# First version of a hand-synchronised kernel for gated quantised attention plus a gated linear layer, with five concurrent engine programs

A Trainium2 kernel in raw Bass, reviewed for correctness before it was run.

## The reference

~~~python
import numpy as np
import jax
import jax.numpy as jnp
def _softmax(x, axis=-1):
    return jax.nn.softmax(x, axis=axis)
def _gelu(x):
    return jax.nn.gelu(x, approximate=True)
def _silu(x):
    return jax.nn.silu(x)
def _sigmoid(x):
    return jax.nn.sigmoid(x)
def _layernorm(x, axis=-1, eps=1e-05):
    m = jnp.mean(x, axis=axis, keepdims=True)
    v = jnp.var(x, axis=axis, keepdims=True)
    return (x - m) / jnp.sqrt(v + eps)
def _scatter_add(tgt, idx, src, axis=0):
    return tgt.at[idx].add(src)
def _segment_sum(src, seg, n):
    return jax.ops.segment_sum(src, seg, n)
kernel_name = 'mk_flamingo_gated_d1_seqx_r4_43e1e3'
def setup_inputs(seed: int=0):
    np.random.seed(seed)
    _w = jnp.asarray
    def _rec_inputs():
        import jax
        import jax.numpy as jnp
        _rk = jax.random.key(seed)
        x = -0.000125 + 0.9999 * jax.random.normal(jax.random.fold_in(_rk, 1), (2, 512, 1024), jnp.float32)
        _lenS = 512 - jax.random.randint(jax.random.fold_in(_rk, 7), (2,), 0, max(1, 512 // 4) + 1, jnp.int32)
        _lenS2 = 1024 - jax.random.randint(jax.random.fold_in(_rk, 8), (2,), 0, max(1, 1024 // 4) + 1, jnp.int32)
        _ctx_4096P = jax.random.normal(jax.random.fold_in(_rk, 11), (2, 16, 1024), jnp.float32)
        _ctx_4096c = jax.random.dirichlet(jax.random.fold_in(_rk, 511), 0.3 * jnp.ones((16,), jnp.float32), (2, 1024))
        _ctx_4096t = jnp.einsum('bsk,bkd->bsd', _ctx_4096c, _ctx_4096P)
        _ctx_4096t = _ctx_4096t * jax.lax.rsqrt(jnp.mean(jnp.square(_ctx_4096t)) + 1e-12) * 0.953939
        ctx_4096 = -5.72187e-05 + 0.999849 * (_ctx_4096t + 0.3 * jax.random.normal(jax.random.fold_in(_rk, 611), (2, 1024, 1024), jnp.float32))
        _g = jax.random.normal(jax.random.fold_in(_rk, 9001), (2, 1), jnp.float32)
        _g = jnp.sign(_g) * jnp.maximum(jnp.abs(_g), 1.0) + (_g == 0) * 1.0
        g_xattn = _g[0]
        g_ffn = _g[1]
        return (x, ctx_4096, g_xattn, g_ffn)
    x, ctx_4096, g_xattn, g_ffn = _rec_inputs()
    def _L0_xattn_setup():
        import jax, jax.numpy as jnp
        import numpy as np
        QMIN = 0.0
        QMAX = 255.0
        def fake_quant(x, scale, zp):
            s = scale.reshape(())
            z = zp.reshape(())
            q = jnp.clip(jnp.round(x / s + z), QMIN, QMAX)
            return (q - z) * s
        key = jax.random.key(seed)
        k1, k2 = jax.random.split(key)
        B, M, K, N = (4, 512, 1024, 1024)
        x1 = jax.random.normal(k1, (B, M, K), dtype=jnp.float32)
        x2 = jax.random.normal(k2, (B, K, N), dtype=jnp.float32)
        x1_scale = jnp.full((1,), 8.0 / 255.0, dtype=jnp.float32)
        x1_zp = jnp.full((1,), 128.0, dtype=jnp.float32)
        x2_scale = jnp.full((1,), 8.0 / 255.0, dtype=jnp.float32)
        x2_zp = jnp.full((1,), 128.0, dtype=jnp.float32)
        return {'x1': x1, 'x2': x2, 'x1_scale': x1_scale, 'x1_zp': x1_zp, 'x2_scale': x2_scale, 'x2_zp': x2_zp}
    _L0_xattn_all = _L0_xattn_setup()
    _L0_xattn_in = {k: v for k, v in _L0_xattn_all.items() if k in ('x1_scale', 'x1_zp', 'x2_scale', 'x2_zp')}
    del _L0_xattn_all
    def _L0_ffn_setup():
        import jax, jax.numpy as jnp
        import numpy as np
        def _simulate_fp8_e4m3(w):
            return w.astype(jnp.float8_e4m3fn).astype(jnp.float32)
        key = jax.random.key(seed)
        k_x, k_w, k_s, k_b = jax.random.split(key, 4)
        B, S, D_in, D_out = (4, 512, 1024, 1024)
        x = jax.random.normal(k_x, (B, S, D_in), dtype=jnp.bfloat16)
        w_real = jax.random.normal(k_w, (D_out, D_in), dtype=jnp.float32) * 0.02
        weight_scale = jnp.array([0.001], dtype=jnp.float32)
        weight = _simulate_fp8_e4m3(w_real / weight_scale)
        bias = jax.random.normal(k_b, (D_out,), dtype=jnp.float32) * 0.02
        return {'x': x, 'weight': weight, 'weight_scale': weight_scale, 'bias': bias}
    _L0_ffn_all = _L0_ffn_setup()
    _L0_ffn_in = {k: v for k, v in _L0_ffn_all.items() if k in ('weight', 'weight_scale', 'bias')}
    del _L0_ffn_all
    return {'x': x, 'ctx_4096': ctx_4096, 'g_xattn': g_xattn, 'g_ffn': g_ffn, 'L0_xattn_x1_scale': _L0_xattn_in['x1_scale'], 'L0_xattn_x1_zp': _L0_xattn_in['x1_zp'], 'L0_xattn_x2_scale': _L0_xattn_in['x2_scale'], 'L0_xattn_x2_zp': _L0_xattn_in['x2_zp'], 'L0_ffn_weight': _L0_ffn_in['weight'], 'L0_ffn_weight_scale': _L0_ffn_in['weight_scale'], 'L0_ffn_bias': _L0_ffn_in['bias']}
def reference(x, ctx_4096, g_xattn, g_ffn, L0_xattn_x1_scale, L0_xattn_x1_zp, L0_xattn_x2_scale, L0_xattn_x2_zp, L0_ffn_weight, L0_ffn_weight_scale, L0_ffn_bias):
    import jax
    import jax.numpy as jnp
    def _L0_xattn_ref(x1, x2, x1_scale, x1_zp, x2_scale, x2_zp):
        import jax, jax.numpy as jnp
        import numpy as np
        QMIN = 0.0
        QMAX = 255.0
        def fake_quant(x, scale, zp):
            s = scale.reshape(())
            z = zp.reshape(())
            q = jnp.clip(jnp.round(x / s + z), QMIN, QMAX)
            return (q - z) * s
        q1 = fake_quant(x1, x1_scale, x1_zp)
        q2 = fake_quant(x2, x2_scale, x2_zp)
        return jnp.matmul(q1, q2)
    def _L0_ffn_ref(x, weight, weight_scale, bias):
        import jax, jax.numpy as jnp
        import numpy as np
        def _simulate_fp8_e4m3(w):
            return w.astype(jnp.float8_e4m3fn).astype(jnp.float32)
        out_dtype = x.dtype
        w_deq = (weight * weight_scale).astype(out_dtype)
        out = jnp.einsum('bsi,oi->bso', x, w_deq)
        out = out + bias.astype(out_dtype)
        return out.astype(out_dtype)
    x = x + jnp.tanh(g_xattn[0]) * _L0_xattn_ref(_layernorm(x, axis=-1), ctx_4096, L0_xattn_x1_scale, L0_xattn_x1_zp, L0_xattn_x2_scale, L0_xattn_x2_zp)
    x = x + jnp.tanh(g_ffn[0]) * _L0_ffn_ref(_layernorm(x, axis=-1), L0_ffn_weight, L0_ffn_weight_scale, L0_ffn_bias)
    return x
_drawn_inputs = setup_inputs
def setup_inputs(seed=0):
    import zlib
    import numpy as np
    out = dict(_drawn_inputs(seed))
    spreads = {}
    factors = {'L0_ffn_bias': 64.0}
    for name, (base, spread) in spreads.items():
        noise = np.random.default_rng([zlib.crc32(name.encode()), seed]).standard_normal(out[name].shape)
        drawn = base * np.exp(spread * noise) if base else spread * noise
        out[name] = jnp.asarray(drawn.astype(out[name].dtype))
    for name, factor in factors.items():
        out[name] = (out[name] * factor).astype(out[name].dtype)
    return out
~~~

## The kernel

A first version; none has passed the check yet.

The kernel computes both gated residual steps for eight 128-row tiles while keeping all of `y` in SBUF. It fake-quantises the layer-normed rows and the context to exact integers with the `MAGIC` rounding constant, multiplies them in bf16, and folds scales and tanh gates into `cA` and `cB`. The second layer norm is lifted by 2^10 and split into fp16 high and low parts so that two fp16 matmuls give near-fp32 precision. The second batch's loads and preparation are interleaved by hand with the first batch's feed-forward work, using counting semaphores.

~~~python
import concourse.bass as bass
from concourse import mybir
from contextlib import ExitStack
def gated_quant_matmul_ffn_kernel(nc, x, ctx_kv, w_t, bias, params, out):
    fp32, bf16, fp16 = mybir.dt.float32, mybir.dt.bfloat16, mybir.dt.float16
    ALU = mybir.AluOpType
    ACT = mybir.ActivationFunctionType
    P = 128
    BATCH, SEQ, D = x.shape
    KT = D // P
    TPB = SEQ // P
    NT = BATCH * TPB
    HB = 512
    NH = D // HB
    EPS = 1e-5
    MAGIC = 1.5 * 2.0 ** 23
    LIFT = 2.0 ** 10
    x_rows = x.rearrange("b (t p) d -> (b t) p d", p=P)
    out_rows = out.rearrange("b (t p) d -> (b t) p d", p=P)
    ctx_rows = ctx_kv.rearrange("b (k p) n -> b k p n", p=P)
    w_rows = w_t.rearrange("(k p) n -> k p n", p=P)
    stack = ExitStack()
    with stack:
        def sb(name, shape, dt):
            return stack.enter_context(nc.sbuf_tensor(name, shape, dt))
        def pb(name):
            return stack.enter_context(nc.psum_tensor(name, [P, D], fp32))
        def sem(name):
            return stack.enter_context(nc.semaphore(name))
        y = sb("y", [P, NT, D], fp32)
        xr = sb("xr", [P, 2, D], fp32)
        norm = sb("norm", [P, 2, D], fp32)
        ctx_raw = sb("ctx_raw", [P, KT, D], fp32)
        w_raw = sb("w_raw", [P, KT, D], fp32)
        ctx_q = sb("ctx_q", [P, KT, D], bf16)
        w16 = sb("w16", [P, KT, D], fp16)
        aT = sb("aT", [P, NT, KT, P], bf16)
        n_hi = sb("n_hi", [P, KT, P], fp16)
        n_lo = sb("n_lo", [P, KT, P], fp16)
        biasg = sb("biasg", [P, D], fp32)
        ident = sb("ident", [P, P], fp32)
        par = sb("par", [P, 7], fp32)
        th = sb("th", [P, 2], fp32)
        inv = sb("inv", [P, 2], fp32)
        ninv1 = sb("ninv1", [P, 1], fp32)
        zM = sb("zM", [P, 2], fp32)
        nzM1 = sb("nzM1", [P, 1], fp32)
        ss = sb("ss", [P, 1], fp32)
        cA = sb("cA", [P, 1], fp32)
        cB = sb("cB", [P, 1], fp32)
        neghalf = sb("neghalf", [P, 1], fp32)
        stat = sb("stat", [P, 2, NT, NH, 6], fp32)
        mv = sb("mv", [P, 2, NT, 2], fp32)
        ve = sb("ve", [P, 2, NT], fp32)
        rstd = sb("rstd", [P, 2, NT], fp32)
        coef = sb("coef", [P, 2, NT, 3], fp32)
        bank_a, bank_b, bank_t0, bank_t1 = pb("bank_a"), pb("bank_b"), pb("bank_t0"), pb("bank_t1")
        params_in, bias_in = sem("params_in"), sem("bias_in")
        x_in = [sem(f"x_in{i}") for i in range(TPB)]
        ctx_in = [sem(f"ctx_in{i}") for i in range(KT)]
        w_in = [sem(f"w_in{i}") for i in range(KT)]
        out_written = sem("out_written")
        ident_ready, zero_ready, half_ready = sem("ident_ready"), sem("zero_ready"), sem("half_ready")
        tanh_ready, par_chain, par_ready = sem("tanh_ready"), sem("par_chain"), sem("par_ready")
        bias_ready = sem("bias_ready")
        x_stat, x_mv, x_coef, x_relu, x_round = sem("x_stat"), sem("x_mv"), sem("x_coef"), sem("x_relu"), sem("x_round")
        x_T, aT_ready = sem("x_T"), sem("aT_ready")
        ctx_relu, ctx_round, ctx_ready = sem("ctx_relu"), sem("ctx_round"), sem("ctx_ready")
        w_ready = sem("w_ready")
        att_done, y_sum, y_stat, y_mv, y_coef = sem("att_done"), sem("y_sum"), sem("y_stat"), sem("y_mv"), sem("y_coef")
        norm_ready, y_T, hi_ready, lo_ready = sem("norm_ready"), sem("y_T"), sem("hi_ready"), sem("lo_ready")
        yb_ready, ffn_done, out_ready = sem("yb_ready"), sem("ffn_done"), sem("out_ready")
        pool_step = sem("pool_step")
        block = stack.enter_context(nc.Block())
        @block.sync
        def _(sp):
            sp.dma_start(par[:, :], params).then_inc(params_in, 16)
            for t in range(TPB):
                sp.dma_start(y[:, t, :], x_rows[t]).then_inc(x_in[t], 16)
            for k in range(KT):
                sp.dma_start(ctx_raw[:, k, :], ctx_rows[0, k]).then_inc(ctx_in[k], 16)
            sp.dma_start(biasg[:, :], bias.broadcast_to([P, D])).then_inc(bias_in, 16)
            for k in range(KT):
                sp.dma_start(w_raw[:, k, :], w_rows[k]).then_inc(w_in[k], 16)
            for t in range(TPB):
                sp.dma_start(y[:, TPB + t, :], x_rows[TPB + t]).then_inc(x_in[t], 16)
            for k in range(KT):
                sp.wait_ge(ctx_ready, k + 1)
                sp.dma_start(ctx_raw[:, k, :], ctx_rows[1, k]).then_inc(ctx_in[k], 16)
            for t in range(NT):
                for h in range(NH):
                    sp.wait_ge(out_ready, NH * t + h + 1)
                    sp.dma_start(out_rows[t][:, h * HB:(h + 1) * HB],
                                 y[:, t, h * HB:(h + 1) * HB]).then_inc(out_written, 16)
            sp.wait_ge(out_written, 16 * NT * NH)
        @block.gpsimd
        def _(pool):
            nc.gpsimd.memset(neghalf[:, :], -0.5).then_inc(half_ready, 1)
            nc.gpsimd.memset(ident[:, :], 0.0).then_inc(zero_ready, 1)
            pool.wait_ge(zero_ready, 1)
            nc.gpsimd.affine_select(out=ident[:, :], in_=ident[:, :], compare_op=ALU.not_equal, fill=1.0, base=0,
                                    pattern=[[-1, P]], channel_multiplier=1).then_inc(ident_ready, 1)
            steps = [0]
            def step(ins):
                steps[0] += 1
                ins.then_inc(pool_step, 1)
                pool.wait_ge(pool_step, steps[0])
            def coefficients(ln, t):
                c = coef[:, ln, t, :]
                unit = inv[:, 0:1] if ln == 0 else LIFT
                nunit = ninv1[:, :] if ln == 0 else -LIFT
                zero = par[:, 4:5] if ln == 0 else 0.0
                step(nc.gpsimd.tensor_scalar(ve[:, ln, t:t + 1], mv[:, ln, t, 1:2], EPS, None, ALU.add))
                step(nc.gpsimd.tensor_tensor(rstd[:, ln, t:t + 1], ve[:, ln, t:t + 1], neghalf[:, :], ALU.pow))
                nc.gpsimd.tensor_scalar(c[:, 0:1], rstd[:, ln, t:t + 1], unit, None, ALU.mult)
                step(nc.gpsimd.tensor_scalar(c[:, 1:2], rstd[:, ln, t:t + 1], nunit, None, ALU.mult))
                nc.gpsimd.tensor_scalar(c[:, 2:3], mv[:, ln, t, 0:1], c[:, 1:2], zero, ALU.mult,
                                        ALU.add).then_inc(x_coef if ln == 0 else y_coef, 1)
            def x_coefficients(t):
                pool.wait_ge(x_mv, t + 1)
                coefficients(0, t)
            def y_coefficients(t):
                pool.wait_ge(y_mv, t + 1)
                coefficients(1, t)
            def add_bias(t):
                pool.wait_ge(norm_ready, t + 1)
                nc.gpsimd.tensor_tensor(y[:, t, :], y[:, t, :], biasg[:, :], ALU.add).then_inc(yb_ready, 1)
            pool.wait_ge(half_ready, 1)
            pool.wait_ge(par_ready, 1)
            for t in range(TPB):
                x_coefficients(t)
            y_coefficients(0)
            for t in range(TPB):
                x_coefficients(TPB + t)
            pool.wait_ge(bias_ready, 1)
            for t in range(NT):
                if t + 1 < NT:
                    y_coefficients(t + 1)
                add_bias(t)
        @block.scalar
        def _(act):
            act.wait_ge(params_in, 16)
            nc.scalar.activation(th[:, :], par[:, 0:2], ACT.Tanh).then_inc(tanh_ready, 1)
            def quantise_x(t):
                act.wait_ge(x_coef, t + 1)
                if t >= 2:
                    act.wait_ge(x_T, t - 1)
                nc.scalar.activation(xr[:, t % 2, :], y[:, t, :], ACT.Relu, bias=coef[:, 0, t, 2:3],
                                     scale=coef[:, 0, t, 0:1]).then_inc(x_relu, 1)
            def keep_x(t):
                act.wait_ge(x_T, t + 1)
                src = (bank_t0, bank_t1)[t % 2] if t < TPB else bank_t1
                nc.scalar.activation(aT[:, t, :, :].rearrange("p k m -> p (k m)"), src[:, :], ACT.Identity,
                                     bias=nzM1[:, :]).then_inc(aT_ready, 1)
            def quantise_ctx(b, k):
                act.wait_ge(ctx_in[k], 16 * (b + 1))
                nc.scalar.activation(ctx_raw[:, k, :], ctx_raw[:, k, :], ACT.Relu, bias=par[:, 5:6],
                                     scale=inv[:, 1:2]).then_inc(ctx_relu, 1)
            def normalise(t):
                act.wait_ge(y_coef, t + 1)
                if t >= 2:
                    act.wait_ge(y_T, t - 1)
                nc.scalar.activation(norm[:, t % 2, :], y[:, t, :], ACT.Identity, bias=coef[:, 1, t, 2:3],
                                     scale=coef[:, 1, t, 0:1]).then_inc(norm_ready, 1)
            def keep_high(t):
                act.wait_ge(y_T, t + 1)
                for h in range(NH):
                    nc.scalar.copy(n_hi[:, h * 4:h * 4 + 4, :].rearrange("p k m -> p (k m)"),
                                   bank_t0[:, h * HB:(h + 1) * HB]).then_inc(hi_ready, 1)
            act.wait_ge(par_ready, 1)
            quantise_x(0)
            quantise_x(1)
            for t in range(TPB):
                keep_x(t)
                if t + 2 < TPB:
                    quantise_x(t + 2)
                if t >= 2:
                    quantise_ctx(0, t - 2)
            for k in range(2, KT):
                quantise_ctx(0, k)
            normalise(0)
            keep_high(0)
            quantise_x(4)
            quantise_x(5)
            normalise(1)
            keep_x(4)
            quantise_x(6)
            keep_x(5)
            quantise_x(7)
            keep_high(1)
            quantise_ctx(1, 0)
            quantise_ctx(1, 1)
            normalise(2)
            keep_x(6)
            keep_x(7)
            quantise_ctx(1, 2)
            quantise_ctx(1, 3)
            keep_high(2)
            quantise_ctx(1, 4)
            quantise_ctx(1, 5)
            normalise(3)
            quantise_ctx(1, 6)
            quantise_ctx(1, 7)
            keep_high(3)
            for t in range(TPB, NT):
                normalise(t)
                keep_high(t)
        @block.vector
        def _(dve):
            dve.wait_ge(params_in, 16)
            nc.vector.reciprocal(inv[:, :], par[:, 2:4]).then_inc(par_chain, 1)
            nc.vector.tensor_scalar(zM[:, :], par[:, 4:6], MAGIC, None, ALU.add)
            nc.vector.tensor_scalar(nzM1[:, :], par[:, 4:5], -1.0, -MAGIC, ALU.mult, ALU.add)
            nc.vector.tensor_tensor(ss[:, :], par[:, 2:3], par[:, 3:4], ALU.mult).then_inc(par_chain, 1)
            dve.wait_ge(par_chain, 2)
            dve.wait_ge(tanh_ready, 1)
            nc.vector.tensor_scalar(ninv1[:, :], inv[:, 0:1], -1.0, None, ALU.mult)
            nc.vector.tensor_tensor(cA[:, :], ss[:, :], th[:, 0:1], ALU.mult)
            nc.vector.tensor_scalar(cB[:, :], th[:, 1:2], par[:, 6:7], 1.0 / LIFT, ALU.mult,
                                    ALU.mult).then_inc(par_ready, 1)
            def x_statistics(t):
                b, i = divmod(t, TPB)
                dve.wait_ge(x_in[i], 16 * (b + 1))
                for h in range(NH):
                    nc.vector.bn_stats(stat[:, 0, t, h, :], y[:, t, h * HB:(h + 1) * HB]).then_inc(x_stat, 1)
                dve.wait_ge(x_stat, NH * (t + 1))
                nc.vector.bn_aggr(mv[:, 0, t, :], stat[:, 0, t, :, :].rearrange("p h s -> p (h s)")).then_inc(x_mv, 1)
            def round_x(t):
                dve.wait_ge(x_relu, t + 1)
                nc.vector.tensor_scalar(xr[:, t % 2, :], xr[:, t % 2, :], 255.0, MAGIC, ALU.min,
                                        ALU.add).then_inc(x_round, 1)
            def round_ctx(b, k):
                dve.wait_ge(ctx_relu, KT * b + k + 1)
                nc.vector.tensor_scalar(ctx_raw[:, k, :], ctx_raw[:, k, :], 255.0, MAGIC, ALU.min,
                                        ALU.add).then_inc(ctx_round, 1)
            def keep_ctx(b, k):
                dve.wait_ge(ctx_round, KT * b + k + 1)
                if b == 1:
                    dve.wait_ge(att_done, TPB)
                nc.vector.tensor_scalar(ctx_q[:, k, :], ctx_raw[:, k, :], zM[:, 1:2], None,
                                        ALU.subtract).then_inc(ctx_ready, 1)
            def cast_w(k):
                dve.wait_ge(w_in[k], 16)
                nc.vector.tensor_copy(w16[:, k, :], w_raw[:, k, :]).then_inc(w_ready, 1)
            def att_bank(t):
                return (bank_t0, bank_b, bank_t1, bank_a)[t] if t < TPB else bank_a
            def add_attention(t):
                dve.wait_ge(att_done, t + 1)
                for h in range(NH):
                    cols = slice(h * HB, (h + 1) * HB)
                    nc.vector.scalar_tensor_tensor(out=y[:, t, cols], in0=att_bank(t)[:, cols], scalar=cA[:, 0:1],
                                                   in1=y[:, t, cols], op0=ALU.mult, op1=ALU.add).then_inc(y_sum, 1)
            def y_statistics(t):
                for h in range(NH):
                    dve.wait_ge(y_sum, NH * t + h + 1)
                    nc.vector.bn_stats(stat[:, 1, t, h, :], y[:, t, h * HB:(h + 1) * HB]).then_inc(y_stat, 1)
                dve.wait_ge(y_stat, NH * (t + 1))
                nc.vector.bn_aggr(mv[:, 1, t, :], stat[:, 1, t, :, :].rearrange("p h s -> p (h s)")).then_inc(y_mv, 1)
            def keep_low(t):
                for h in range(NH):
                    dve.wait_ge(hi_ready, NH * t + h + 1)
                    nc.vector.tensor_tensor(n_lo[:, h * 4:h * 4 + 4, :].rearrange("p k m -> p (k m)"),
                                            bank_t0[:, h * HB:(h + 1) * HB],
                                            n_hi[:, h * 4:h * 4 + 4, :].rearrange("p k m -> p (k m)"),
                                            ALU.subtract).then_inc(lo_ready, 1)
            def add_ffn(t):
                dve.wait_ge(yb_ready, t + 1)
                for h in range(NH):
                    cols = slice(h * HB, (h + 1) * HB)
                    dve.wait_ge(ffn_done, NH * t + h + 1)
                    nc.vector.scalar_tensor_tensor(out=y[:, t, cols], in0=bank_b[:, cols], scalar=cB[:, 0:1],
                                                   in1=y[:, t, cols], op0=ALU.mult, op1=ALU.add).then_inc(out_ready, 1)
            x_statistics(0)
            x_statistics(1)
            round_x(0)
            x_statistics(2)
            round_x(1)
            x_statistics(3)
            round_x(2)
            round_x(3)
            for k in range(KT):
                round_ctx(0, k)
                if k > 0:
                    keep_ctx(0, k - 1)
            keep_ctx(0, KT - 1)
            dve.wait_ge(bias_in, 16)
            nc.vector.tensor_scalar(biasg[:, :], biasg[:, :], th[:, 1:2], None, ALU.mult).then_inc(bias_ready, 1)
            cast_w(0)
            cast_w(1)
            add_attention(0)
            y_statistics(0)
            add_attention(1)
            cast_w(2)
            cast_w(3)
            cast_w(4)
            keep_low(0)
            cast_w(5)
            cast_w(6)
            cast_w(7)
            add_attention(2)
            add_attention(3)
            x_statistics(4)
            x_statistics(5)
            y_statistics(1)
            round_x(4)
            x_statistics(6)
            round_x(5)
            x_statistics(7)
            y_statistics(2)
            round_x(6)
            round_x(7)
            add_ffn(0)
            keep_low(1)
            round_ctx(1, 0)
            round_ctx(1, 1)
            keep_ctx(1, 0)
            round_ctx(1, 2)
            keep_ctx(1, 1)
            y_statistics(3)
            round_ctx(1, 3)
            keep_ctx(1, 2)
            add_ffn(1)
            keep_low(2)
            round_ctx(1, 4)
            keep_ctx(1, 3)
            round_ctx(1, 5)
            keep_ctx(1, 4)
            round_ctx(1, 6)
            keep_ctx(1, 5)
            round_ctx(1, 7)
            keep_ctx(1, 6)
            keep_ctx(1, 7)
            for t in range(2, NT):
                add_ffn(t)
                if t + 1 < NT:
                    keep_low(t + 1)
                if t + 2 < NT:
                    add_attention(t + 2)
                    y_statistics(t + 2)
        @block.tensor
        def _(pe):
            def transpose_rows(bank, rows):
                for k in range(KT):
                    last = nc.tensor.transpose(bank[:, k * P:(k + 1) * P], rows[:, k * P:(k + 1) * P], ident[:, :])
                return last
            def transpose_x(t):
                pe.wait_ge(x_round, t + 1)
                if t < TPB:
                    if t >= 2:
                        pe.wait_ge(aT_ready, t - 1)
                    transpose_rows((bank_t0, bank_t1)[t % 2], xr[:, t % 2, :]).then_inc(x_T, 1)
                else:
                    if t == TPB:
                        pe.wait_ge(y_sum, NH * 3)
                    pe.wait_ge(aT_ready, t)
                    transpose_rows(bank_t1, xr[:, t % 2, :]).then_inc(x_T, 1)
            def transpose_y(t):
                pe.wait_ge(norm_ready, t + 1)
                if t == 0:
                    pe.wait_ge(y_sum, NH)
                else:
                    pe.wait_ge(lo_ready, NH * t)
                transpose_rows(bank_t0, norm[:, t % 2, :]).then_inc(y_T, 1)
            def attention_step(bank, t, k):
                for h in range(NH):
                    cols = slice(h * HB, (h + 1) * HB)
                    last = nc.tensor.matmul(bank[:, cols], aT[:, t, k, :], ctx_q[:, k, cols],
                                            start=(k == 0), stop=(k == KT - 1))
                return last
            def attention(t):
                pe.wait_ge(ctx_ready, NT * 2)
                pe.wait_ge(aT_ready, t + 1)
                pe.wait_ge(y_sum, NH * t)
                for k in range(KT):
                    last = attention_step(bank_a, t, k)
                last.then_inc(att_done, 1)
            def ffn(t):
                pe.wait_ge(lo_ready, NH * (t + 1))
                for h in range(NH):
                    cols = slice(h * HB, (h + 1) * HB)
                    if t == 0:
                        pe.wait_ge(y_sum, NH * 2)
                    else:
                        pe.wait_ge(out_ready, NH * (t - 1) + h + 1)
                    for k in range(KT):
                        if t == 0 and h == 0:
                            pe.wait_ge(w_ready, k + 1)
                        nc.tensor.matmul(bank_b[:, cols], n_hi[:, k, :], w16[:, k, cols], start=(k == 0), stop=False)
                        last = nc.tensor.matmul(bank_b[:, cols], n_lo[:, k, :], w16[:, k, cols], start=False,
                                                stop=(k == KT - 1))
                    last.then_inc(ffn_done, 1)
            pe.wait_ge(ident_ready, 1)
            for t in range(TPB):
                transpose_x(t)
            pe.wait_ge(aT_ready, TPB)
            for k in range(KT):
                pe.wait_ge(ctx_ready, k + 1)
                for t in range(TPB):
                    last = attention_step((bank_t0, bank_b, bank_t1, bank_a)[t], t, k)
                    if k == KT - 1:
                        last.then_inc(att_done, 1)
            transpose_y(0)
            ffn(0)
            transpose_x(4)
            transpose_x(5)
            transpose_y(1)
            ffn(1)
            transpose_x(6)
            transpose_x(7)
            transpose_y(2)
            for t in range(2, NT):
                ffn(t)
                if t + 1 < NT:
                    transpose_y(t + 1)
                if t + 2 < NT:
                    attention(t + 2)
def kernel(x, ctx_4096, g_xattn, g_ffn, L0_xattn_x1_scale, L0_xattn_x1_zp, L0_xattn_x2_scale, L0_xattn_x2_zp,
           L0_ffn_weight, L0_ffn_weight_scale, L0_ffn_bias):
    import numpy as np
    import concourse.bacc as bacc
    from concourse.bass_utils import run_bass_kernel_spmd
    params = np.concatenate([np.asarray(a).reshape(1) for a in (
        g_xattn, g_ffn, L0_xattn_x1_scale, L0_xattn_x2_scale, L0_xattn_x1_zp, L0_xattn_x2_zp, L0_ffn_weight_scale)])
    arrays = {
        "x": np.ascontiguousarray(x),
        "ctx_kv": np.ascontiguousarray(ctx_4096),
        "w_t": np.ascontiguousarray(np.asarray(L0_ffn_weight).T),
        "bias": np.ascontiguousarray(np.asarray(L0_ffn_bias).reshape(1, -1)),
        "params": np.ascontiguousarray(np.broadcast_to(params, (128, params.shape[0]))),
    }
    nc = bacc.Bacc("TRN2", target_bir_lowering=False, num_devices=1)
    args = [nc.dram_tensor(n, a.shape, mybir.dt.from_np(a.dtype), kind="ExternalInput").ap() for n, a in arrays.items()]
    out = nc.dram_tensor("out", arrays["x"].shape, mybir.dt.float32, kind="ExternalOutput").ap()
    gated_quant_matmul_ffn_kernel(nc, *args, out)
    r = run_bass_kernel_spmd(nc, [arrays], core_ids=[0])
    return r.results[0]["out"]
~~~

## The check

The check is the build for the chip, then a run in the instruction-level simulator with its race detector on. The run must end, and the outputs must be finite and agree with the reference within bounds. The ways it can end:

A. it passes
B. a data race: two accesses to the same memory (SBUF, PSUM or DRAM) that nothing orders, a PSUM bank conflict among them
C. a semaphore race: a wait that different increments can meet, or an increment or clear that is not ordered with a wait and can change what the wait sees
D. deadlock or hang: instructions wait on each other for ever, whether the build finds the cycle, the simulator stops, or the run times out
E. NaN or inf turns up in an output or on the way
F. wrong values: finite, but they differ from the reference by more than the check allows
G. a read of memory that was never written or still holds another tile's data, or an access out of bounds
H. the build refuses the kernel: no space, an operand or instruction that the hardware rules do not allow, or a check of the builder such as low-precision accumulation
I. the chip stops the program with an error

## The review, before the run

**Input semaphores (least trusted).** The first four x loads use `sp.dma_start(y[:, t, :], x_rows[t]).then_inc(x_in[t], 16)`. After the context, bias and weight loads, SP issues `sp.dma_start(y[:, TPB + t, :], x_rows[TPB + t]).then_inc(x_in[t], 16)` on the same four semaphores. No `wait_ge` stands on SP between the two groups.

The reader is `dve.wait_ge(x_in[i], 16 * (b + 1))`. For tile 0 it needs 16, but 32 increments may be in flight. Up to sixteen engines post +1 each as they finish, so a mix of both transfers can make 16.

The Trainium skill's DMA page (DMA: Bandwidth & Descriptors) says that completion is not FIFO per issuing engine and asks for one semaphore per in-flight transfer. The destinations are disjoint, so there is no buffer hazard, but the `b = 0` wait does not identify its load. The 21 DMAs between the two uses make an early finish unlikely in time, yet they order nothing.

`ctx_in[k]` is also used twice, but safely. SP first waits `ctx_ready >= k + 1`, and that follows ACT's wait for the first 16. `w_in`, `params_in` and `bias_in` have one DMA each. `out_written` is waited only at its total, 16·8·2 = 256.

**PSUM.** Four [128, 1024] fp32 tensors fill all eight banks.
- `bank_t0`/`bank_t1`: x tiles 2 and 3 wait `aT_ready` 1 and 2, and attention waits for 4.
- `transpose_y(0)` waits `y_sum` 2, so attention tile 0 has been drained. `transpose_x(4)` waits 6, so tile 2 has left `bank_t1`.
- `bank_b`: `ffn(0)` waits `y_sum` 4. Later halves wait `out_ready >= 2(t-1)+h+1`.
- `bank_a`: `attention(t)` waits `y_sum >= 2t`.
- `keep_low` follows `keep_high` one half behind, so ACT and DVE are on different banks. Each accumulation group has its own bank and starts once.

**SBUF reuse.**
- `xr`: `quantise_x(t)` waits `x_T >= t - 1`, which is the transpose of tile t-2. `norm` uses the same rule with `y_T`.
- `n_hi`/`n_lo`: `keep_high(t)` waits `y_T >= t+1`. PE issues that transpose after `ffn(t-1)` and after `lo_ready >= 2t`.
- `ctx_q`: batch 1 waits `att_done >= 4`.
- `y`: `add_bias` waits `norm_ready`, `add_ffn` waits `yb_ready`, and the store waits `out_ready`.
- The tensors use about 169 KiB per partition, so they fit.

**Same-engine dependencies.** Pool's scalar chain waits on `pool_step`. The DVE statistics wait on `x_stat`, `y_sum` and `y_stat`. `zM` and `nzM1` precede the second `par_chain` increment, which DVE waits for. `cA` reaches `add_attention` through `par_ready`, ACT and PE.

**Deadlock.** The riskiest stretch is Pool's four `x_coefficients(TPB + t)` calls ahead of `y_coefficients(1)`. DVE reaches `x_statistics(7)` needing only `x_relu` 6, and ACT gives that before `normalise(1)`. `round_x(6)` then needs ACT past `normalise(1)` and `keep_x(4)`, whose inputs are complete. The steady loop also advances: `y_statistics(t+2)` comes before the `add_ffn` whose bias Pool adds after those coefficients.

**Numerics.** Clipping before rounding equals clipping after it for integer bounds. Adding 1.5·2^23 rounds half to even, and q minus 128 is exact in bf16. Multiplying by a reciprocal can flip rare rounding ties by one step. fp8-valued weights are exact in fp16. A normalised row is bounded by 32, and 32·1024 is below the fp16 maximum. `bn_stats` gives the biased variance that the reference wants.

**Build.** Matmul outputs stay within 512 columns. Pool touches no PSUM. Each DVE operation has at most one PSUM tensor input. `ALU.pow` in a Pool `tensor_tensor` is the one operand form not proven by anything shown.

Chances: A 24%, B 8%, C 56%, D 2%, E 1%, F 3%, G 1%, H 4%, I 1%.

Forecast: C

## The result

The version failed with a semaphore race.

~~~text
SemaphoreRace: SP (I-74) increments semaphore 102:x_in0 from 16 to 32 and is not ordered after DVE (I-432)'s wait for it >= 16, which can be met by SP (I-53) (incremented it to 16) and also by this update: on hardware the wait may pass after either.
~~~

## The repair

A later version passed the same check. Against the failing version:

~~~diff
--- before.py
+++ after.py
@@ -56,7 +56,7 @@
         coef = sb("coef", [P, 2, NT, 3], fp32)
         bank_a, bank_b, bank_t0, bank_t1 = pb("bank_a"), pb("bank_b"), pb("bank_t0"), pb("bank_t1")
         params_in, bias_in = sem("params_in"), sem("bias_in")
-        x_in = [sem(f"x_in{i}") for i in range(TPB)]
+        x_in = [sem(f"x_in{i}") for i in range(NT)]
         ctx_in = [sem(f"ctx_in{i}") for i in range(KT)]
         w_in = [sem(f"w_in{i}") for i in range(KT)]
         out_written = sem("out_written")
@@ -83,7 +83,7 @@
             for k in range(KT):
                 sp.dma_start(w_raw[:, k, :], w_rows[k]).then_inc(w_in[k], 16)
             for t in range(TPB):
-                sp.dma_start(y[:, TPB + t, :], x_rows[TPB + t]).then_inc(x_in[t], 16)
+                sp.dma_start(y[:, TPB + t, :], x_rows[TPB + t]).then_inc(x_in[TPB + t], 16)
             for k in range(KT):
                 sp.wait_ge(ctx_ready, k + 1)
                 sp.dma_start(ctx_raw[:, k, :], ctx_rows[1, k]).then_inc(ctx_in[k], 16)
@@ -219,8 +219,7 @@
             nc.vector.tensor_scalar(cB[:, :], th[:, 1:2], par[:, 6:7], 1.0 / LIFT, ALU.mult,
                                     ALU.mult).then_inc(par_ready, 1)
             def x_statistics(t):
-                b, i = divmod(t, TPB)
-                dve.wait_ge(x_in[i], 16 * (b + 1))
+                dve.wait_ge(x_in[t], 16)
                 for h in range(NH):
                     nc.vector.bn_stats(stat[:, 0, t, h, :], y[:, t, h * HB:(h + 1) * HB]).then_inc(x_stat, 1)
                 dve.wait_ge(x_stat, NH * (t + 1))
@@ -368,7 +367,7 @@
                                             start=(k == 0), stop=(k == KT - 1))
                 return last
             def attention(t):
-                pe.wait_ge(ctx_ready, NT * 2)
+                pe.wait_ge(ctx_ready, BATCH * KT)
                 pe.wait_ge(aT_ready, t + 1)
                 pe.wait_ge(y_sum, NH * t)
                 for k in range(KT):
~~~

## Which parts matter

Each of these was run through the same check:

- the repair without its part at lines 371 to 371 (from `pe.wait_ge(ctx_ready, NT * 2)`) of the failing version: passed the check
- only the part of the repair at lines 86 to 86 (from `sp.dma_start(y[:, TPB + t, :], x_rows[TPB + t]).then_inc(x_in[t], 16)`) of the failing version: was refused by the build ("IndexError: list index out of range /   line 434, in kernel: gated_quant_matmul_ffn_kernel(nc, *args, out) /   line 75, in gated_quant_matmul_ffn_kernel: @block.sync")
- only the part of the repair at lines 222 to 223 (from `b, i = divmod(t, TPB)`) of the failing version: was refused by the build ("IndexError: list index out of range /   line 433, in kernel: gated_quant_matmul_ffn_kernel(nc, *args, out) /   line 208, in gated_quant_matmul_ffn_kernel: @block.vector")
- the repair without its part at lines 59 to 59 (from `x_in = [sem(f"x_in{i}") for i in range(TPB)]`) of the failing version: was refused by the build ("IndexError: list index out of range /   line 433, in kernel: gated_quant_matmul_ffn_kernel(nc, *args, out) /   line 75, in gated_quant_matmul_ffn_kernel: @block.sync")
- the repair without its part at lines 222 to 223 (from `b, i = divmod(t, TPB)`) of the failing version: deadlocked ("DeadlockException: Deadlock detected! / simulate(): machine quiescent with 29 timeline(s) still parked — deadlock: /   core 0 I-183: parked on SemWait { wait: SyncWait { sync_type: semaphore, id: 135, ant_name: Some("x_mv"), wait_mode: sem_ge_imm, wait_value: Some(5), wait_reg: None }, receive_overhead_ns: 35 }")
- only the part of the repair at lines 59 to 59 (from `x_in = [sem(f"x_in{i}") for i in range(TPB)]`) of the failing version: failed with a semaphore race, as before

## Why

The fault is one semaphore counting two loads that nothing keeps apart. SP runs `sp.dma_start(y[:, t, :], x_rows[t]).then_inc(x_in[t], 16)` for tiles 0 to 3. It then issues eight context loads, the bias load and eight weight loads. After those comes `sp.dma_start(y[:, TPB + t, :], x_rows[TPB + t]).then_inc(x_in[t], 16)` on the same four semaphores. No `wait_ge` stands on SP before that second loop.

The reader is `dve.wait_ge(x_in[i], 16 * (b + 1))`. The message names `x_in0` and a wait for 16. Only `x_statistics(0)` waits for that value on `x_in[0]`, because `x_statistics(4)` waits for 32.

I-53 is the load of tile 0 and I-74 is the load of tile 4. Twenty DMAs lie between them: three x loads, eight context loads, one bias load and eight weight loads. This matches the difference of 21 between the two numbers. SP may issue I-74 whether or not DVE has passed its wait, so either increment can be the one that satisfies `>= 16`. The message names only `x_in0`; by the code the other three semaphores have the same pattern.

The data buffers are not in conflict. The two loads write different tiles of `y`. What is lost is the meaning of the wait: 16 no longer proves that tile 0 has landed.

Three parts of the repair remove the fault together:
- `x_in` gets `NT` semaphores instead of `TPB`.
- The second load loop increments `x_in[TPB + t]`.
- The wait becomes `dve.wait_ge(x_in[t], 16)`.

Each semaphore then receives one load of 16 and serves one wait of 16, so no other update can meet it. This is a cure, since the ambiguity is gone from the program.

The runs show that none of the three stands alone:
- With only the larger list, the race stays, because the four new semaphores are never used.
- With only the new increment index, or only the new wait, the build stops with `IndexError: list index out of range`, because index 4 does not exist in a list of four. The repair without the larger list stops the same way.
- The repair without the new wait deadlocks. On DVE, `x_statistics(4)` begins with a wait for `x_in[0] >= 32`, and its `bn_aggr` with the fifth `x_mv` increment comes after that wait. With one load per semaphore, `x_in[0]` stops at 16. On Pool, `x_coefficients(4)`, which comes after `y_coefficients(0)`, waits for `x_mv >= 5`, as the message prints. Pool therefore waits for DVE, and DVE waits for a count that never comes. The DVE half is read from the code, since the excerpt prints only the `x_mv` wait.

The change from `NT * 2` to `BATCH * KT` has nothing to do with it. Both are 16 here, and the repair passes without that part.

`ctx_in[k]` is also used for two loads and was left alone. There, `sp.wait_ge(ctx_ready, k + 1)` stands before the second load. It follows, through `keep_ctx`, `round_ctx` and `quantise_ctx`, from ACT's wait for the first 16. A similar wait on SP before each second x load, for example `sp.wait_ge(x_mv, t + 1)`, should also order the two uses (not run). It would hold the loads back until those statistics are done.

## On a chip

By the Trainium skill's page DMA: Bandwidth & Descriptors, yes in principle: the engines of a DMA post their increments separately, so part counts from two loads in flight can add to 16 before the first has fully landed, and `bn_stats` could then read part of `y[:, 0, :]` too early. That page reports such stale reads in a test program, but no chip run of this kernel is shown. With twenty DMAs between the two loads, how often it would happen here is not settled.

## The review in hindsight

The review found the fault and chose the right letter. The deciding step was to look for an SP wait between the two load groups: "No `wait_ge` stands on SP between the two groups." It then did not let the disjoint destinations or the distance in time close the suspicion: "an early finish unlikely in time, yet they order nothing."

It also separated the safe twin correctly. `ctx_in[k]` has two loads as well, but SP first waits on `ctx_ready`, and the later version passed with `ctx_in` unchanged.

One count is off. "The 21 DMAs between the two uses" should be twenty for one semaphore: three x loads, eight context loads, one bias load and eight weight loads. The forecast did not depend on it.

## What to carry to other kernels

When a DMA semaphore is used for a second load, look on the issuing engine for a wait that follows from the reader's wait on the first load. Separate destinations and many DMAs in between do not supply it. Where the second load is a prefetch that should not wait, give each load its own semaphore, and change the allocation, the increment and the wait together: in the runs above, a partial change was refused, deadlocked or left the race.
